# A change to a kernel

A Trainium2 kernel in raw Bass. Each change is traced through the code before it is run; then its result is given, and at the end why.

## The inputs

The reference program's inputs, by name, type and shape:

~~~text
x: float32 [2, 256, 64, 64]
L0_conv_qkv_w: float32 [768, 256]
L0_conv_height_rel: float32 [127, 64]
L0_conv_width_rel: float32 [127, 64]
L0_ffn_gate_w: float32 [256, 8]
L0_ffn_gate_b: float32 [8]
L0_ffn_w1: float32 [8, 256, 1024]
L0_ffn_b1: float32 [8, 1024]
L0_ffn_w2: float32 [8, 1024, 256]
L0_ffn_b2: float32 [8, 256]
~~~

## The kernel

This version passes the check below. Parts that the changes do not touch are left out, as marked.

~~~python
import concourse.bass as bass
from concourse import mybir
from contextlib import ExitStack
F32 = mybir.dt.float32
F16 = mybir.dt.float16
I32 = mybir.dt.int32
U32 = mybir.dt.uint32
ALU = mybir.AluOpType
ACT = mybir.ActivationFunctionType
AX = mybir.AxisListType
P = 128
BATCH, C, SIDE = 2, 256, 64
TOK = SIDE * SIDE
HEADS, DH = 4, 64
KC = C // P
NT = TOK // P
QB = 512
NB = TOK // QB
SUB = QB // P
ROWS = QB // SIDE
UNITS = TOK // (2 * P)
NBUF = 4
VW = 2 * DH + 1
WIN = 2 * SIDE - 1
WINP = SIDE - 1 + P
EXPERTS, FF, CAP = 8, 1024, 1280
TT = BATCH * NT
# ... lines 28 to 33 stand in the diff
SHIFT = 7.0
POOL_UNITS = UNITS // 4
VEC_UNITS = UNITS - POOL_UNITS
HALVES = 2 * UNITS
AHEAD = 8
U_CHAIN = 12
def halves_in(u, more, more2):
# ... lines 41 to 47 left out
assert VEC_UNITS % 2 == 0
assert AHEAD + 2 * U_CHAIN == HALVES and UNITS == 16
SG = 8
NSG = NT // SG
NG4 = 4
START = 1
def wait_apart(eng, sem, count, passed):
# ... lines 55 to 61 stand in the diff
        return ctx.enter_context(nc.semaphore(name))
    XN = sb("XN", [P, KC, TOK], F32)
    T = sb("T", [P, NT, C], F32)
    V = sb("V", [P, HEADS, NT, VW + 1], F16)
    VS = sb("VS", [P, NT, VW + 1], F16)
    QA = sb("QA", [P, TOK], F16)
# ... lines 68 to 72 left out
    PH = sb("PH", [P, NBUF, 2, QB], F16)
# ... lines 74 to 78 left out
    RELH = sb("RELH", [DH, 2, WINP], F16)
    RELL = sb("RELL", [DH, 2, WINP], F16)
# ... lines 81 to 88 left out
    WB = sb("WB", [DH, 2, 2 * P], F16)
# ... lines 90 to 104 left out
    SP = ctx.enter_context(nc.psum_tensor("SP", [P, 4, 512], F32))
# ... lines 106 to 117 left out
    GB = sb("GB", [P, EXPERTS], F32)
    IE = sb("IE", [P, EXPERTS], F32)
    IDS = sb("IDS", [P, TT], I32)
    LG = sb("LG", [P, NT, EXPERTS], F32)
    CNT = sb("CNT", [P, EXPERTS], F32)
# ... lines 123 to 129 stand in the diff
    CUM = PFF[:, 5 * NT * EXPERTS:6 * NT * EXPERTS].rearrange("p (e t) -> p e t", e=EXPERTS)
    RTAB = sb("RTAB", [P, 10, NT], F32)
    RNAMES = ("max", "sum", "prob", "code", "pos", "kept", "rel", "rel2", "slot", "w")
    def R_(name):
        return RTAB[:, RNAMES.index(name), :]
    s_passed = sem("s_passed")
    s_zero = sem("s_zero")
# ... lines 137 to 146 left out
    s_ones = sem("s_ones")
    s_rel = sem("s_rel")
    s_t = sem("s_t")
    s_wh = sem("s_wh")
# ... lines 151 to 189 left out
    s_td = sem("s_td")
    s_xd = [sem(f"s_xd{i}") for i in range(2)]
    NCONST = 11
    with nc.Block() as block:
        @block.sync
        def _(sp):
            sp.dma_start(REL[:, 0, 0:WIN], hrt).then_inc(s_const, 16)
            sp.dma_start(REL[:, 1, 0:WIN], wrt).then_inc(s_const, 16)
            sp.dma_start(WV[:], wv.rearrange("(k p) n -> p k n", p=P)).then_inc(s_const, 16)
            sp.dma_start(KA[DH:P, :], onehots[0]).then_inc(s_const, 16)
            sp.dma_start(KB[DH:P, :], onehots[0]).then_inc(s_const, 16)
            sp.dma_start(KCC[DH:P, :], onehots[1]).then_inc(s_const, 16)
            sp.dma_start(IDF[:], ident_h).then_inc(s_const, 16)
            sp.dma_start(GW[:], gate_w.rearrange("(k p) e -> p k e", p=P)).then_inc(s_const, 16)
            sp.dma_start(UT[:], utri).then_inc(s_const, 16)
# ... lines 205 to 214 stand in the diff
                    sp.wait_ge(s_qkl, START + (b * HEADS + h) * NB)
# ... lines 216 to 228 stand in the diff
        def _(pool):
            nc.gpsimd.memset(ONEH[:], 1.0)
            nc.gpsimd.memset(REL[:, :, WIN:WINP], 0.0)
            nc.gpsimd.memset(EPS6[:], 1e-6)
            nc.gpsimd.memset(EPS5[:], 1e-5)
            nc.gpsimd.memset(V[:, :, :, DH:DH + 1], S16)
# ... lines 235 to 243 stand in the diff
                    pool.wait_ge(s_dup, b * HEADS + h + 1)
                    wait_apart(pool, s_r, START + n, s_passed)
                    win = bass.ds(j * (-ROWS) + (SIDE - ROWS), 2 * SIDE)
                    nc.gpsimd.tensor_copy(WB[:, 0, 0:2 * SIDE], RELH[:, 0, win])
                    nc.gpsimd.tensor_copy(WB[:, 1, 0:2 * SIDE], RELL[:, 0, win])
                    nc.gpsimd.tensor_copy(QS[:, 0, :], QA[0:DH, bass.ds(j * QB, QB)])
                    nc.gpsimd.tensor_copy(QS[:, 1, :], QC[0][0:DH, bass.ds(j * QB, QB)]).then_inc(s_win, 1)
                def low_units(n, lo, hi):
                    for i in range(lo, hi):
                        wait_apart(pool, s_e, n * UNITS + 4 * i + 4 + NBUF, s_passed)
                        nc.gpsimd.tensor_tensor(PL[:, 3, :, :], PFP[:], PH[:, 3, :, :], ALU.subtract).then_inc(s_plp, 1)
                with pool.Fori(0, HEADS) as h:
                    n0 = (b * HEADS + h) * NB
                    windows(h, n0, 0)
                    with pool.Fori(0, NB - 1) as j:
                        low_units(n0 + j, 0, 2)
                        windows(h, n0 + j + 1, j + 1)
                        low_units(n0 + j, 2, POOL_UNITS)
                    low_units(n0 + NB - 1, 0, POOL_UNITS)
                wait_apart(pool, s_slots, START + b + 1, s_passed)
                for t in range(NT):
                    nc.gpsimd.indirect_dma_start(slot_tab, bass.IndirectOffsetOnAxis(ap=SCAT[:, t:t + 1], axis=0),
                                                 IDW[:, t, :], None, bounds_check=SLOTS - 1, oob_is_err=False)\
                      .then_inc(s_sc, 16)
                pool.wait_ge(s_sc, (b + 1) * (NT * 16))
                pool.sem_inc(s_scd, 1)
            pool.wait_ge(s_sc, TT * 16)
        @block.tensor
        def _(pe):
            mm = nc.tensor.matmul
# ... lines 274 to 287 left out
            def add_values(n, u):
# ... lines 289 to 294 left out
                for ns in range(SUB):
                    out = PV[:, ns // 2, (ns % 2) * VW:(ns % 2 + 1) * VW]
                    for i in range(2):
                        t = 2 * u + i
                        first = t == 0 and ns % 2 == 0
# ... lines 300 to 318 left out
            def height_minus_max(n):
# ... lines 320 to 323 left out
                for r in range(ROWS):
                    hi, lo = (WB[:, i, ROWS - 1 - r:ROWS - 1 - r + SIDE] for i in range(2))
# ... lines 326 to 331 left out
            for s, credit in ((s_e, NBUF), (s_pl, NBUF), (s_pv, NBUF), (s_mxr, 2)):
                pe.sem_inc(s, credit)
            for s in (s_qkl, s_td, s_lge, s_rhl, s_pvs, s_out, s_te, s_rwl, s_r, s_diag, s_lg, s_scd, s_slots, s_plp, *s_xd):
                pe.sem_inc(s, START)
            pe.wait_ge(s_ones, 1)
            pe.wait_ge(s_const, NCONST * 16)
            pe.wait_ge(s_rel, 3)
            with pe.Fori(0, BATCH) as b:
                wait_apart(pe, s_slots, START + b, s_passed)
# ... lines 341 to 361 left out
                with pe.Fori(0, HEADS) as h:
# ... lines 363 to 372 left out
                    for g in range(NB):
                        wait_apart(pe, s_rwl, START + hh * NB + max(g - 3, 0), s_passed)
                        for w in range(ROWS):
                            col = g * ROWS + w
                            hi, lo = (t[:, 1, SIDE - 1 - col:2 * SIDE - 1 - col] for t in (RELH, RELL))
# ... lines 378 to 443 left out
                mm(SP[:, 1, 0:NT * EXPERTS], ONE[:], oh, start=True, stop=True).then_inc(s_cnt, 1)
        @block.scalar
        def _(act):
            A = nc.scalar.activation
            def exp_unit(n, buf_unit):
# ... lines 449 to 451 left out
                if by_pool(buf_unit):
                    wait_apart(act, s_plp, START + n * POOL_UNITS + buf_unit // 4, s_passed)
# ... lines 454 to 457 left out
                src = SP[:, 2 * (buf_unit % 2):2 * (buf_unit % 2) + 2, :]
                A(PH[:, buf_unit % NBUF, :, :], src, ACT.Exp, scale=1.0 / (S16 * S16))
                A(pf, src, ACT.Exp, scale=1.0 / (S16 * S16)).then_inc(s_e, 1)
            def height_high(n, j):
                wait_apart(act, s_r, START + n + 1, s_passed)
# ... lines 463 to 465 left out
            def diagonal(n):
                act.wait_ge(s_rel, 3)
                act.wait_ge(s_r, START + n)
                wait_apart(act, s_mneg, n + 1, s_passed)
                for ns in range(SUB):
                    last = A(DIAG[:, ns, :], IDH[:], ACT.Copy, scale=MNEG[:, ns:ns + 1])
                last.then_inc(s_diag, 1)
            act.wait_ge(s_const, NCONST * 16)
# ... lines 474 to 480 stand in the diff
                    A(RSTD[:, g * SG:(g + 1) * SG], MV[:, g * SG:(g + 1) * SG, 1], ACT.Sqrt,
                      bias=(EPS5 if phase else EPS6)[:]).then_inc(s_ts, 1)
                root(0, 0)
                root(0, 1)
                def value_high(i):
# ... lines 486 to 490 left out
                for t in range(NT):
# ... lines 492 to 494 left out
                    A(XN[:, :, t * P:(t + 1) * P], SP[:, t % 4, 0:C].rearrange("p (k n) -> p k n", k=KC), ACT.Copy).then_inc(s_te, 1)
# ... lines 496 to 499 left out
                with act.Fori(0, HEADS) as h:
                    hh = b * HEADS + h
                    for c in range(NB):
# ... lines 503 to 505 left out
                        A(KA[0:DH, col], SP[DH:P, c % 4, :], ACT.Copy, scale=QK).then_inc(s_qkh, 1)
                    for g in range(NB):
                        act.wait_ge(s_rw, hh * NB + g + 1)
                        A(QA[DH:P, :].rearrange("p (h w) -> p w h", w=SIDE)[:, g * ROWS:(g + 1) * ROWS, :],
                          SP[0:DH, g % 4, :].rearrange("p (w h) -> p w h", w=ROWS), ACT.Copy).then_inc(s_rwh, 1)
                    n0 = hh * NB
                    A(VS[:, :, 0:VW], V[:, bass.ds(h, 1), :, 0:VW].rearrange("p o t v -> p (o t) v"), ACT.Copy)
                    for i in range(2):
                        wait_apart(act, s_xd[i], START + b * (NT // NG4 // 2 * 16), s_passed)
                    A(QBf[0:DH, :], QA[0:DH, :], ACT.Copy)
                    A(KCC[0:DH, :], KA[0:DH, :], ACT.Copy)
                    wait_apart(act, s_qkl, START + (hh + 1) * NB, s_passed)
                    A(QC[1][0:DH, :], QC[0][0:DH, :], ACT.Copy).then_inc(s_dup, 1)
# ... lines 519 to 540 left out
                for t in range(NT):
# ... lines 542 to 545 left out
                    A(XTT[:, t % 4, :], SP[:, t % 4, 0:C], ACT.Copy).then_inc(s_te, 1)
                act.wait_ge(s_sh, b + 1)
                A(EX[:], LG[:], ACT.Exp).then_inc(s_ex, 1)
        @block.vector
        def _(dve):
            def low_unit(n, buf_unit):
# ... lines 552 to 554 left out
                nc.vector.tensor_tensor(PL[:, buf_unit % NBUF, :, :], PF[:, vec_index(buf_unit) % 2, :, :], PH[:, buf_unit % NBUF, :, :],
                                        ALU.subtract).then_inc(s_pl, 1)
# ... lines 557 to 560 left out
            def row_maximum(n):
# ... lines 562 to 565 left out
                nc.vector.scalar_tensor_tensor(G2[64:P], rh[64:P, :, 0:SIDE], S16, G[64:P], ALU.mult, ALU.add).then_inc(s_g2, 1)
# ... lines 567 to 570 left out
                nc.vector.tensor_scalar(MNEG[:], MROW[:], -1.0 / S16, S16 * SHIFT, ALU.mult, ALU.add).then_inc(s_mneg, 1)
# ... lines 572 to 580 left out
            with dve.Fori(0, BATCH) as b:
# ... lines 582 to 622 left out
                with dve.Fori(0, HEADS) as h:
                    hh = b * HEADS + h
                    for c in range(NB):
# ... lines 626 to 629 left out
                        nc.vector.scalar_tensor_tensor(KB[0:DH, col], SP[DH:P, c % 4, :], QK, KA[0:DH, col], ALU.mult,
                                                       ALU.subtract).then_inc(s_qkl, 1)
                    for g in range(NB):
# ... lines 633 to 635 left out
                        nc.vector.tensor_tensor(wide(QBf), SP[0:DH, g % 4, :].rearrange("p (w h) -> p w h", w=ROWS), wide(QA),
                                                ALU.subtract).then_inc(s_rwl, 1)
# ... lines 638 to 650 left out
                    def attention_out(n, j):
                        dve.wait_ge(s_pvs, START + n + 1)
                        nc.vector.reciprocal(PVR[:], PVS[:, :, DH]).then_inc(s_pvr, 1)
                        nc.vector.tensor_tensor(PVO[:], PVS[:, :, 0:DH], PVS[:, :, DH + 1:VW], ALU.add).then_inc(s_pvo, 1)
# ... lines 655 to 685 left out
                nc.vector.tensor_copy(LG[:].rearrange("p t e -> p (t e)"), MX[:, 0, 0:NT * EXPERTS]).then_inc(s_lge, 1)
                steps = [0]
                NSTEPS = 18
                def link(ins):
                    ins.then_inc(s_v, 1)
                    steps[0] += 1
                    wait_apart(dve, s_v, b * NSTEPS + steps[0], s_passed)
# ... lines 693 to 696 left out
                V_ = nc.vector
                wait_apart(dve, s_lge, START + b + 1, s_passed)
# ... lines 699 to 701 left out
                V_.tensor_copy(R_("pos"), R_("max")).then_inc(s_sh, 1)
                link(V_.scalar_tensor_tensor(CA[:], LG[:], 0.0, per_tile(IE[:]), ALU.is_ge, ALU.mult))
                link(V_.tensor_reduce(R_("code"), CA[:], AX.X, ALU.max))
                V_.tensor_tensor(OH[:], CA[:], wide(R_("code")), ALU.is_equal).then_inc(s_oh, 1)
                wait_apart(dve, s_ex, b + 1, s_passed)
                link(V_.tensor_reduce(R_("sum"), EX[:], AX.X, ALU.add))
                V_.reciprocal(R_("prob"), R_("sum"))
                wait_apart(dve, s_cnt, b + 1, s_passed)
# ... lines 710 to 718 left out
                link(V_.tensor_scalar(R_("kept"), R_("pos"), float(CAP), None, ALU.is_lt))
                link(V_.scalar_tensor_tensor(R_("rel"), R_("code"), -float(CAP), R_("pos"), ALU.mult, ALU.add))
                link(V_.tensor_tensor(R_("rel2"), R_("rel"), R_("kept"), ALU.mult))
                link(V_.tensor_scalar(R_("slot"), R_("rel2"), float(SLOTS), None, ALU.add))
                link(V_.tensor_tensor(R_("w"), R_("prob"), R_("kept"), ALU.mult))
                wait_apart(dve, s_scd, START + b, s_passed)
# ... lines 725 to 797 stand in the diff
    s_h = sem("e_hidden")
# ... lines 799 to 884 stand in the diff
                def hidden(c):
                    t0, nt = CHUNKS[c]
                    sl = slice(t0 * P, (t0 + nt) * P)
# ... lines 888 to 958 stand in the diff
                        wait_apart(act, s_h, m * HU + g + 1, s_passed)
                        src = HP[:, g % 3, 0:nt * P]
                        bias = B1[:, bass.ds(m, 1), f]
# ... lines 962 to 995 stand in the diff
                        g = c * KF + f
# ... lines 997 to 1009 stand in the diff
                          .then_inc(s_y1, 1)
                        w = SLOT[:, bass.ds(n, 1), 1].bitcast(F32)
                        wait_apart(dve, s_y1, n + 1, s_passed)
                        V_.tensor_scalar(YP_[:], YT[:], w, 0.0, ALU.mult, ALU.max)
                        V_.tensor_scalar(YN_[:], YT[:], w, 0.0, ALU.mult, ALU.min).then_inc(s_y2, 1)
                        wait_apart(dve, s_y2, n + 1, s_passed)
                        V_.tensor_scalar(MP[:], YP_[:], FMAX, None, ALU.is_gt)
                        V_.tensor_scalar(MN[:], YN_[:], -FMAX, None, ALU.is_lt).then_inc(s_y3, 1)
                        wait_apart(dve, s_y3, n + 1, s_passed)
# ... lines 1019 to 1092 stand in the diff
    from concourse.bass_utils import run_bass_kernel_spmd
    nc = bacc.Bacc("TRN2", target_bir_lowering=False, num_devices=1)
    x = np.asarray(inputs["x"]).reshape(BATCH, C, TOK)
    qkv = np.asarray(inputs["L0_conv_qkv_w"])
    heads = qkv.reshape(3, HEADS, DH, C)
# ... lines 1098 to 1100 left out
    arrays = {
# ... lines 1102 to 1109 left out
        "iota_e": np.tile(np.arange(EXPERTS, 0, -1, dtype=np.float32), (P, 1)),
# ... lines 1111 to 1127 left out
~~~

## The check

Each version is built for the chip and then run in the instruction-level simulator with its race detector on. The run must end, and the outputs must be finite and agree with the reference within bounds. A version can fail by a data race, a semaphore race, a deadlock, NaN or inf, wrong values, a read of memory that it has not written, or a refusal by the build. The simulator fills memory that was never written with NaN and refuses most reads of bytes that still belong to an earlier tile. The race detector takes semaphore waits and drains, with what follows from them, as order. Queue order serves between TensorE's matmuls and transposes, except in the row-tile case below; on another engine it does not order a compute instruction's write after an earlier compute instruction's read, whatever the distance. It also counts as data races, when nothing orders them, two engines on one PSUM bank and 32-partition quadrant, reads included; two matmuls from different row tiles of one tiling mode into one bank and quadrant; and two Pool instructions in which different Q7 cores both read or both write the same 16 partitions, the cores being counted from each operand's start partition. A wait on an engine's compute instruction covers its earlier compute instructions. Most reads of SBUF or PSUM bytes last written under another tensor's name are refused, padding included.

## Change 1, to the kernel above

~~~diff
--- before.py
+++ after.py
@@ -28,6 +28,7 @@
 ST = CAP // P
 SLOTS = EXPERTS * CAP
 KF = FF // P
+NONE = 1 << 20
 CHUNKS = [(0, 4), (4, 3), (7, 3)]
 S16 = 16.0
 QK = S16 * DH ** -0.5
@@ -55,7 +56,7 @@
     eng.wait_ge(sem, count)
     eng.sem_inc(passed, 1)
 def attention_and_norm(nc, ctx, xt, whead, wv, hrt, wrt, onehots, ident_h, utri, iota_e, gate_w, gate_b, t_dram, xn_dram,
-                       slot_tab, y_dram, GATH):
+                       slot_tab, out):
     def sb(name, shape, dt):
         return ctx.enter_context(nc.sbuf_tensor(name, shape, dt))
     def sem(name):
@@ -123,7 +124,7 @@
     ONES_T = sb("ONES_T", [P, NT], F32)
     SCAT = sb("SCAT", [P, NT], I32)
     IDW = sb("IDW", [P, NT, 2], I32)
-    ZERO = PH[:].rearrange("p a b n -> p (a b n)").bitcast(I32)[:, 1024:1024 + C]
+    EMPTY = PH[:].rearrange("p a b n -> p (a b n)").bitcast(I32)[:, 0:2 * SLOTS // P]
     PFF = PF[:].rearrange("p a b n -> p (a b n)")
     EX, CA, OH, TOTS, POS = (PFF[:, i * NT * EXPERTS:(i + 1) * NT * EXPERTS].rearrange("p (t e) -> p t e", e=EXPERTS)
                              for i in range(5))
@@ -205,10 +206,9 @@
             sp.dma_start(GB[:], gate_b.partition_broadcast(P)).then_inc(s_const, 16)
             sp.dma_start(IE[:], iota_e).then_inc(s_const, 16)
             sp.wait_ge(s_ones, 1)
-            sp.dma_start(slot_tab.rearrange("(p t) w -> p (t w)", p=P), ZERO[:, 0:2 * SLOTS // P]).then_inc(s_zero, 16)
-            sp.dma_start(y_dram[SLOTS:SLOTS + 1, :], ZERO[0:1, :].bitcast(F32)).then_inc(s_zero, 16)
+            sp.dma_start(slot_tab.rearrange("(p t) w -> p (t w)", p=P), EMPTY).then_inc(s_zero, 16)
             with sp.Fori(0, BATCH) as b:
-                wait_apart(sp, s_td, START + b * 16, s_passed)
+                wait_apart(sp, s_td, START + b * 32, s_passed)
                 sp.wait_ge(s_lge, START + b)
                 sp.dma_start(T[:], xt[bass.ds(b, 1)].rearrange("o (t p) c -> p (o t) c", p=P)).then_inc(s_t, 16)
                 with sp.Fori(0, HEADS) as h:
@@ -216,13 +216,14 @@
                     sp.dma_start(WH[:], whead[bass.ds(h, 1)].rearrange("o (k p) n -> p (o k) n", p=P)).then_inc(s_wh, 16)
                 sp.wait_ge(s_out, START + (b + 1) * (HEADS * NB))
                 sp.dma_start(t_dram[bass.ds(b * NT, NT)].rearrange("t p c -> p t c"), T[:]).then_inc(s_td, 16)
+                sp.dma_start(out[bass.ds(b * NT, NT)].rearrange("t p c -> p t c"), T[:]).then_inc(s_td, 16)
                 for g in range(NT // NG4):
                     sp.wait_ge(s_tn, (b * 2 + 1) * NT + (g + 1) * NG4)
                     half = XNT[:, (g % 2) * NG4:(g % 2 + 1) * NG4, :]
                     sp.dma_start(xn_dram[bass.ds(b * NT + g * NG4, NG4)].rearrange("t p c -> p t c"), half)\
                       .then_inc(s_xd[g % 2], 16)
-            sp.wait_ge(s_td, START + BATCH * 16)
-            sp.wait_ge(s_zero, 32)
+            sp.wait_ge(s_td, START + BATCH * 32)
+            sp.wait_ge(s_zero, 16)
             for i in range(2):
                 sp.wait_ge(s_xd[i], START + BATCH * (NT // NG4 // 2) * 16)
         @block.gpsimd
@@ -235,9 +236,11 @@
             nc.gpsimd.memset(ONE[:], 1.0)
             nc.gpsimd.memset(ONES_T[:], 1.0)
             nc.gpsimd.memset(CNT[:], 0.0)
-            nc.gpsimd.memset(ZERO, 0).then_inc(s_ones, 1)
+            slots = EMPTY.rearrange("p (t w) -> p t w", w=2)
+            nc.gpsimd.memset(slots[:, :, 1], 0)
+            nc.gpsimd.memset(slots[:, :, 0], NONE).then_inc(s_ones, 1)
             nc.gpsimd.iota(IDS[:], [[P, TT]], channel_multiplier=1).then_inc(s_ids, 1)
-            pool.wait_ge(s_zero, 32)
+            pool.wait_ge(s_zero, 16)
             with pool.Fori(0, BATCH) as b:
                 def windows(h, n, j):
                     pool.wait_ge(s_rel, 3)
@@ -474,7 +477,7 @@
             act.wait_ge(s_ones, 1)
             A(RELH[:], REL[:], ACT.Copy).then_inc(s_rel, 1)
             A(IDH[:], IDF[:], ACT.Copy).then_inc(s_rel, 1)
-            act.wait_ge(s_zero, 32)
+            act.wait_ge(s_zero, 16)
             with act.Fori(0, BATCH) as b:
                 def root(phase, g):
                     act.wait_ge(s_mv, (b * 2 + phase) * NSG + g + 1)
@@ -725,73 +728,84 @@
                 dve.wait_ge(s_ids, 1)
                 V_.tensor_copy(SCAT[:], R_("slot"))
                 V_.tensor_copy(IDW[:, :, 0], IDS[:, bass.ds(b * NT, NT)])
-                V_.tensor_copy(IDW[:, :, 1].bitcast(F32), R_("w"))
-                link(V_.tensor_copy(GATH[:, bass.ds(b * NT, NT)], R_("slot")))
+                link(V_.tensor_copy(IDW[:, :, 1].bitcast(F32), R_("w")))
                 V_.tensor_copy(R_("rel"), R_("w")).then_inc(s_slots, 1)
                 assert steps[0] == NSTEPS
 def build(nc, xt, whead, wv, hrt, wrt, onehots, ident, utri, iota_e, gate_w, gate_b, w1, b1, w2, b2, out):
     t_dram = nc.dram_tensor("t_dram", [TT, P, C], F32, kind="Internal").ap()
     xn_dram = nc.dram_tensor("xn_dram", [TT, P, C], F32, kind="Internal").ap()
     slot_tab = nc.dram_tensor("slot_tab", [SLOTS, 2], I32, kind="Internal").ap()
-    y_dram = nc.dram_tensor("y_dram", [SLOTS + 1, C], F32, kind="Internal").ap()
-    with ExitStack() as keep:
-        GATH = keep.enter_context(nc.sbuf_tensor("GATH", [P, TT], I32))
-        with ExitStack() as ctx:
-            attention_and_norm(nc, ctx, xt, whead, wv, hrt, wrt, onehots, ident, utri, iota_e, gate_w, gate_b, t_dram,
-                               xn_dram, slot_tab, y_dram, GATH)
-        with ExitStack() as ctx:
-            experts(nc, ctx, ident, w1, b1, w2, b2, xn_dram, slot_tab, y_dram)
-        with ExitStack() as ctx:
-            combine(nc, ctx, GATH, y_dram, t_dram, out)
-def experts(nc, ctx, ident, w1, b1, w2, b2, xn_dram, slot_tab, y_dram):
+    with ExitStack() as ctx:
+        attention_and_norm(nc, ctx, xt, whead, wv, hrt, wrt, onehots, ident, utri, iota_e, gate_w, gate_b, t_dram,
+                           xn_dram, slot_tab, out)
+    with ExitStack() as ctx:
+        experts(nc, ctx, ident, w1, b1, w2, b2, xn_dram, t_dram, slot_tab, out)
+def experts(nc, ctx, ident, w1, b1, w2, b2, xn_dram, t_dram, slot_tab, out):
     XS, WS, HS = 16.0, 256.0, 16.0
-    NXG = 5
+    NY = 5
     NPC = 8
     PIECE = KC * FF // NPC
     FMAX = 3.4028234663852886e38
-    def sbx(name, shape, dt):
+    NCH = len(CHUNKS)
+    HU = NCH * KF
+    SPLIT_AT = {(3 * q) // 2: q for q in range(2 * NPC)}
+    TURN_AT = {0: 0, 2: 1, 4: 2, 6: 3, 8: 4, 16: 5, 18: 6, 20: 7, 22: 8}
+    LAST_TURN = ST - 1
+    POOL_PIECES = (1, 4, 7, 10, 13)
+    VEC_PIECES = tuple(q for q in range(2 * NPC) if q not in POOL_PIECES)
+    NVP, NPP = len(VEC_PIECES), len(POOL_PIECES)
+    VEC_W1, POOL_W1 = (len([q for q in pieces if q < NPC]) for pieces in (VEC_PIECES, POOL_PIECES))
+    assert len(TURN_AT) == ST - 1 and max(SPLIT_AT) < HU
+    def sb(name, shape, dt):
         return ctx.enter_context(nc.sbuf_tensor(name, shape, dt))
     def sem(name):
         return ctx.enter_context(nc.semaphore(name))
-    ID = sbx("ID", [P, P], F32)
-    SLOT = sbx("SLOT", [P, SLOTS // P, 2], I32)
-    YT = sbx("YT", [P, C], F32)
-    YP_ = sbx("YP_", [P, C], F32)
-    YN_ = sbx("YN_", [P, C], F32)
-    MP = sbx("MP", [P, C], I32)
-    MN = sbx("MN", [P, C], I32)
-    LIM = sbx("LIM", [P, 2, C], F32)
+    ID = sb("ID", [P, P], F32)
+    SLOT = sb("SLOT", [P, SLOTS // P, 2], I32)
+    FROM = sb("FROM", [P, SLOTS // P], I32)
+    XC = sb("XC", [P, 2, ST], I32)
+    TC = sb("TC", [P, ST], I32)
+    OC = sb("OC", [P, ST], I32)
+    XG = sb("XG", [P, ST, C], F32)
+    TG = sb("TG", [P, ST, C], F32)
+    XTH = sb("XTH", [P, 2, KC, CAP], F16)
+    XTL = sb("XTL", [P, 2, KC, CAP], F16)
+    W1F = sb("W1F", [P, KC * FF], F32)
+    W2F = sb("W2F", [P, KF * C], F32)
+    W1P = [sb(f"W1P{i}", [P, 2, KC * FF], F16) for i in range(2)]
+    W2P = [sb(f"W2P{i}", [P, 2, KF * C], F16) for i in range(2)]
+    B1F = sb("B1F", [P, EXPERTS, KF], F32)
+    B1 = sb("B1", [P, EXPERTS, KF], F32)
+    B2 = sb("B2", [P, EXPERTS, C], F32)
+    HH = sb("HH", [P, NCH, KF, 512], F16)
+    HL = sb("HL", [P, NCH, KF, 512], F16)
+    HF = sb("HF", [P, 2, 512], F32)
+    YT = sb("YT", [P, C], F32)
+    YP_ = sb("YP_", [P, C], F32)
+    YN_ = sb("YN_", [P, C], F32)
+    MP = sb("MP", [P, C], I32)
+    MN = sb("MN", [P, C], I32)
+    LIM = sb("LIM", [P, 2, C], F32)
+    YS = sb("YS", [P, NY, C], F32)
+    OS = sb("OS", [P, NY, C], F32)
     PS = ctx.enter_context(nc.psum_tensor("PS", [P, 8, 512], F32))
     TRP, HP, YP = PS[:, 0:2, :], PS[:, 2:5, :], PS[:, 5:8, :]
+    s_passed = sem("e_passed")
     s_lim = sem("e_lim")
     s_idx = sem("e_slots")
-    s_y1 = sem("e_y_bias")
-    s_y2 = sem("e_y_parts")
-    s_y3 = sem("e_y_masks")
-    s_y4 = sem("e_y_limits")
-    W1F = sbx("W1F", [P, KC * FF], F32)
-    W2F = sbx("W2F", [P, KF * C], F32)
-    W1P = [sbx(f"W1P{i}", [P, 2, KC * FF], F16) for i in range(2)]
-    W2P = [sbx(f"W2P{i}", [P, 2, KF * C], F16) for i in range(2)]
-    B1F = sbx("B1F", [P, EXPERTS, KF], F32)
-    B1 = sbx("B1", [P, EXPERTS, KF], F32)
-    B2 = sbx("B2", [P, EXPERTS, C], F32)
-    SLOTC = sbx("SLOTC", [P, 2, ST], I32)
-    XG = sbx("XG", [P, NXG, C], F32)
-    XTH = sbx("XTH", [P, 2, KC, CAP], F16)
-    XTL = sbx("XTL", [P, 2, KC, CAP], F16)
-    HH = sbx("HH", [P, 3, KF, 512], F16)
-    HL = sbx("HL", [P, 3, KF, 512], F16)
-    HF = sbx("HF", [P, 2, 512], F32)
-    YS = sbx("YS", [P, NXG, C], F32)
-    s_passed = sem("e_passed")
+    s_from = sem("e_from")
     s_b = sem("e_bias")
     s_b1 = sem("e_bias_scaled")
-    s_w = sem("e_weights")
+    s_w1 = sem("e_w1")
+    s_w2 = sem("e_w2")
     s_wh = sem("e_w_high")
     s_wl = sem("e_w_low")
-    s_xg = [sem(f"e_gathered{i}") for i in range(NXG)]
-    s_ic = sem("e_index")
+    s_wlp = sem("e_w_low_pool")
+    s_ws = sem("e_w_scaled")
+    s_xc = sem("e_x_index")
+    s_oc = sem("e_out_index")
+    s_xg = [sem(f"e_gathered{i}") for i in range(ST)]
+    s_tg = [sem(f"e_residual{i}") for i in range(ST)]
     s_xt = sem("e_turned")
     s_xh = sem("e_x_high")
     s_xl = sem("e_x_low")
@@ -799,86 +813,143 @@
     s_hh = sem("e_h_high")
     s_hl = sem("e_h_low")
     s_y = sem("e_y")
+    s_y1 = sem("e_y_bias")
+    s_y2 = sem("e_y_parts")
+    s_y3 = sem("e_y_masks")
+    s_y4 = sem("e_y_limits")
     s_ye = sem("e_y_out")
-    s_yd = [sem(f"e_y_dram{i}") for i in range(NXG)]
-    NCH = len(CHUNKS)
-    HU = NCH * KF
+    s_add = sem("e_added")
+    s_od = [sem(f"e_out_dram{i}") for i in range(NY)]
     with nc.Block() as block:
         def each_expert(eng, body):
             with eng.Fori(0, EXPERTS // 2 - 1) as i:
-                body(i * 2, 0, True)
-                body(i * 2 + 1, 1, True)
-            body(EXPERTS - 2, 0, True)
-            body(EXPERTS - 1, 1, False)
+                body(i * 2, 0, True, True)
+                body(i * 2 + 1, 1, True, True)
+            body(EXPERTS - 2, 0, True, False)
+            body(EXPERTS - 1, 1, False, False)
+        def piece(par, q):
+            src, dst = (W1F, W1P[par]) if q < NPC else (W2F, W2P[par])
+            sl = slice((q % NPC) * PIECE, (q % NPC + 1) * PIECE)
+            return src[:, sl], dst[:, 1, sl], dst[:, 0, sl]
         @block.sync
         def _(sp):
             sp.dma_start(SLOT[:], slot_tab.rearrange("(t p) w -> p t w", p=P)).then_inc(s_idx, 16)
+            def load_w1(m):
+                sp.dma_start(W1F[:].rearrange("p (k f) -> p k f", k=KC),
+                             w1[bass.ds(m, 1)].rearrange("o (k p) f -> p (o k) f", p=P)).then_inc(s_w1, 16)
+            def load_w2(m):
+                sp.dma_start(W2F[:].rearrange("p (k c) -> p k c", k=KF),
+                             w2[bass.ds(m, 1)].rearrange("o (k p) c -> p (o k) c", p=P)).then_inc(s_w2, 16)
+            load_w1(0)
+            load_w2(0)
             sp.dma_start(ID[:], ident).then_inc(s_b, 16)
             sp.dma_start(B1F[:], b1).then_inc(s_b, 16)
             sp.dma_start(B2[:], b2.rearrange("e c -> (e c)").partition_broadcast(P).rearrange("p (e c) -> p e c", c=C))\
               .then_inc(s_b, 16)
-            def load(m):
-                sp.dma_start(W1F[:].rearrange("p (k f) -> p k f", k=KC), w1[m].rearrange("(k p) f -> p k f", p=P)).then_inc(s_w, 16)
-                sp.dma_start(W2F[:].rearrange("p (k c) -> p k c", k=KF), w2[m].rearrange("(k p) c -> p k c", p=P)).then_inc(s_w, 16)
             def load_next(m):
-                sp.wait_ge(s_wl, START + m * (2 * NPC))
-                sp.dma_start(W1F[:].rearrange("p (k f) -> p k f", k=KC),
-                             w1[bass.ds(m, 1)].rearrange("o (k p) f -> p (o k) f", p=P)).then_inc(s_w, 16)
-                sp.dma_start(W2F[:].rearrange("p (k c) -> p k c", k=KF),
-                             w2[bass.ds(m, 1)].rearrange("o (k p) c -> p (o k) c", p=P)).then_inc(s_w, 16)
-            def stores(m, lo, hi):
-                for s in range(lo, hi):
-                    sp.wait_ge(s_ye, START + m * ST + s + 1)
-                    sp.dma_start(y_dram[bass.ds(m * CAP + s * P, P), :], YS[:, s % NXG, :]).then_inc(s_yd[s % NXG], 16)
-            load(0)
-            load_next(1)
-            def body(m, par, more):
-                stores(m, 0, CHUNKS[0][1])
-                if more and not (isinstance(m, int) and m + 2 >= EXPERTS):
-                    load_next(m + 2)
-                stores(m, CHUNKS[0][1], ST)
-            each_expert(sp, body)
-            for i in range(NXG):
-                sp.wait_ge(s_yd[i], START + EXPERTS * (ST // NXG) * 16)
+                wait_apart(sp, s_wl, START + m * NVP + VEC_W1, s_passed)
+                wait_apart(sp, s_wlp, START + m * NPP + POOL_W1, s_passed)
+                load_w1(m + 1)
+                wait_apart(sp, s_wl, START + (m + 1) * NVP, s_passed)
+                wait_apart(sp, s_wlp, START + (m + 1) * NPP, s_passed)
+                load_w2(m + 1)
+            with sp.Fori(0, EXPERTS - 1) as m:
+                load_next(m)
         @block.gpsimd
         def _(pool):
             xn = xn_dram.rearrange("t p c -> (t p) c")
-            def gathers(m, par):
-                wait_apart(pool, s_xt, m * ST, s_passed)
-                nc.gpsimd.tensor_copy(SLOTC[:, par, :], SLOT[:, bass.ds(m * ST, ST), 0]).then_inc(s_ic, 1)
-                wait_apart(pool, s_ic, m + 1, s_passed)
-                for s in range(ST):
-                    wait_apart(pool, s_xt, m * ST + s + 1, s_passed)
-                    nc.gpsimd.indirect_dma_start(XG[:, s % NXG, :], None, xn,
-                                                 bass.IndirectOffsetOnAxis(ap=SLOTC[:, par, s:s + 1], axis=0),
-                                                 bounds_check=TT * P - 1, oob_is_err=False).then_inc(s_xg[s % NXG], 16)
+            tt = t_dram.rearrange("t p c -> (t p) c")
+            rows_out = out.rearrange("t p c -> (t p) c")
+            def split_low(m, par, q):
+                wait_apart(pool, s_wh, m * (2 * NPC) + q + 1, s_passed)
+                src, lo, hi = piece(par, q)
+                nc.gpsimd.tensor_scalar(src, src, WS, None, ALU.mult).then_inc(s_ws, 1)
+                wait_apart(pool, s_ws, m * NPP + POOL_PIECES.index(q) + 1, s_passed)
+                nc.gpsimd.tensor_tensor(lo, src, hi, ALU.subtract).then_inc(s_wlp, 1)
+            def take_index(m, par):
+                nc.gpsimd.tensor_copy(XC[:, par, :], FROM[:, bass.ds(m * ST, ST)]).then_inc(s_xc, 1)
+                wait_apart(pool, s_xc, m + 1, s_passed)
+            def gather(m, par, s):
+                wait_apart(pool, s_xt, m * ST + s + 1, s_passed)
+                nc.gpsimd.indirect_dma_start(XG[:, s, :], None, xn, bass.IndirectOffsetOnAxis(ap=XC[:, par, s:s + 1], axis=0),
+                                             bounds_check=TT * P - 1, oob_is_err=False).then_inc(s_xg[s], 16)
+            def residual(s):
+                nc.gpsimd.indirect_dma_start(TG[:, s, :], None, tt, bass.IndirectOffsetOnAxis(ap=TC[:, s:s + 1], axis=0),
+                                             bounds_check=TT * P - 1, oob_is_err=False).then_inc(s_tg[s], 16)
+            def finish(m, s):
+                wait_apart(pool, s_tg[s], (m + 1) * 16, s_passed)
+                if s >= NY:
+                    wait_apart(pool, s_od[s % NY], m * (ST // NY * 16) + 16, s_passed)
+                wait_apart(pool, s_ye, START + m * ST + s + 1, s_passed)
+                nc.gpsimd.tensor_tensor(OS[:, s % NY, :], YS[:, s % NY, :], TG[:, s, :], ALU.add).then_inc(s_add, 1)
+                wait_apart(pool, s_add, m * ST + s + 1 + NY, s_passed)
+                nc.gpsimd.indirect_dma_start(rows_out, bass.IndirectOffsetOnAxis(ap=OC[:, s:s + 1], axis=0), OS[:, s % NY, :],
+                                             None, bounds_check=TT * P - 1, oob_is_err=False).then_inc(s_od[s % NY], 16)
             nc.gpsimd.memset(LIM[:, 0], 10000.0)
             nc.gpsimd.memset(LIM[:, 1], -10000.0).then_inc(s_lim, 1)
-            pool.wait_ge(s_idx, 16)
-            with pool.Fori(0, EXPERTS // 2) as i:
-                gathers(i * 2, 0)
-                gathers(i * 2 + 1, 1)
+            pool.wait_ge(s_from, 1)
+            take_index(0, 0)
+            for s in range(ST):
+                gather(0, 0, s)
+            for q in POOL_PIECES:
+                split_low(0, 0, q)
+            take_index(1, 1)
+            for s in range(ST):
+                gather(1, 1, s)
+            def body(m, par, more, more2):
+                def split(q):
+                    if more:
+                        split_low(m + 1, 1 - par, q)
+                def gathers(lo, hi):
+                    if more2:
+                        for s in range(lo, hi):
+                            gather(m + 2, par, s)
+                nc.gpsimd.tensor_copy(TC[:], FROM[:, bass.ds(m * ST, ST)])
+                nc.gpsimd.tensor_copy(OC[:], SLOT[:, bass.ds(m * ST, ST), 0]).then_inc(s_oc, 1)
+                if more2:
+                    wait_apart(pool, s_xt, (m + 1) * ST + ST, s_passed)
+                    take_index(m + 2, par)
+                wait_apart(pool, s_oc, m + 1, s_passed)
+                for s in range(ST // 2):
+                    residual(s)
+                split(1)
+                for s in range(ST // 2, ST):
+                    residual(s)
+                split(4)
+                gathers(0, 5)
+                split(7)
+                split(10)
+                for s in range(0, 4):
+                    finish(m, s)
+                split(13)
+                gathers(5, 9)
+                for s in range(4, 7):
+                    finish(m, s)
+                gathers(9, 10)
+                for s in range(7, ST):
+                    finish(m, s)
+                for i in range(NY):
+                    wait_apart(pool, s_od[i], (m + 1) * (ST // NY * 16), s_passed)
+            each_expert(pool, body)
         @block.tensor
         def _(pe):
             mm = nc.tensor.matmul
-            pe.sem_inc(s_xt, NXG)
+            pe.sem_inc(s_xt, ST)
             pe.sem_inc(s_y, ST)
             pe.sem_inc(s_hh, 3)
-            for s in (s_wl, s_xl, s_ye, s_hl, *s_yd):
+            pe.sem_inc(s_add, NY)
+            for s in (s_wl, s_wlp, s_xl, s_ye, s_hl):
                 pe.sem_inc(s, START)
             pe.wait_ge(s_b, 48)
-            def body(m, par, more):
-                def turn(mt, lo, hi):
-                    for s in range(lo, hi):
-                        pe.wait_ge(s_xg[s % NXG], (mt * (ST // NXG) + s // NXG + 1) * 16)
-                        pe.wait_ge(s_xl, START + mt * ST + max(s - 1, 0))
-                        for k in range(KC):
-                            last = nc.tensor.transpose(TRP[:, s % 2, k * P:(k + 1) * P], XG[:, s % NXG, k * P:(k + 1) * P], ID[:])
-                        last.then_inc(s_xt, 1)
-                if isinstance(m, str):
-                    turn(0, 0, ST)
-                    return
-                pe.wait_ge(s_wl, START + (m + 1) * (2 * NPC))
+            def turn(mt, s):
+                pe.wait_ge(s_xg[s], (mt + 1) * 16)
+                pe.wait_ge(s_xl, START + mt * ST + max(s - 1, 0))
+                for k in range(KC):
+                    last = nc.tensor.transpose(TRP[:, s % 2, k * P:(k + 1) * P], XG[:, s, k * P:(k + 1) * P], ID[:])
+                last.then_inc(s_xt, 1)
+            def body(m, par, more, more2):
+                pe.wait_ge(s_wl, START + (m + 1) * NVP)
+                pe.wait_ge(s_wlp, START + (m + 1) * NPP)
                 pe.wait_ge(s_xl, START + (m + 1) * ST)
                 w1p = W1P[par][:].rearrange("p a (k f) -> p a k f", k=KC)
                 w2p = W2P[par][:].rearrange("p a (k c) -> p a k c", k=KF)
@@ -888,71 +959,54 @@
                     for f in range(KF):
                         g = c * KF + f
                         pe.wait_ge(s_hh, m * HU + g + 1)
-                        out = HP[:, g % 3, 0:nt * P]
+                        to = HP[:, g % 3, 0:nt * P]
                         fs = slice(f * P, (f + 1) * P)
                         for k in range(KC):
-                            mm(out, w1p[:, 0, k, fs], XTH[:, par, k, sl], start=(k == 0), stop=False)
-                            mm(out, w1p[:, 1, k, fs], XTH[:, par, k, sl], start=False, stop=False)
-                            last = mm(out, w1p[:, 0, k, fs], XTL[:, par, k, sl], start=False, stop=(k == KC - 1))
+                            mm(to, w1p[:, 0, k, fs], XTH[:, par, k, sl], start=(k == 0), stop=False)
+                            mm(to, w1p[:, 1, k, fs], XTH[:, par, k, sl], start=False, stop=False)
+                            last = mm(to, w1p[:, 0, k, fs], XTL[:, par, k, sl], start=False, stop=(k == KC - 1))
                         last.then_inc(s_h, 1)
+                        if more and g in TURN_AT:
+                            turn(m + 1, TURN_AT[g])
                 def rows(c):
                     t0, nt = CHUNKS[c]
                     pe.wait_ge(s_hl, START + m * HU + (c + 1) * KF)
                     for t in range(nt):
                         s = t0 + t
-                        if s >= 3:
-                            pe.wait_ge(s_ye, START + m * ST + s - 2)
-                        else:
-                            pe.wait_ge(s_ye, START + m * ST)
-                        out = YP[:, s % 3, 0:C]
+                        pe.wait_ge(s_ye, START + m * ST + max(s - 2, 0))
+                        to = YP[:, s % 3, 0:C]
+                        hs = slice(t * P, (t + 1) * P)
                         for f in range(KF):
-                            hs = slice(t * P, (t + 1) * P)
-                            mm(out, HH[:, c, f, hs], w2p[:, 0, f, :], start=(f == 0), stop=False)
-                            mm(out, HH[:, c, f, hs], w2p[:, 1, f, :], start=False, stop=False)
-                            last = mm(out, HL[:, c, f, hs], w2p[:, 0, f, :], start=False, stop=(f == KF - 1))
+                            mm(to, HH[:, c, f, hs], w2p[:, 0, f, :], start=(f == 0), stop=False)
+                            mm(to, HH[:, c, f, hs], w2p[:, 1, f, :], start=False, stop=False)
+                            last = mm(to, HL[:, c, f, hs], w2p[:, 0, f, :], start=False, stop=(f == KF - 1))
                         last.then_inc(s_y, 1)
                 hidden(0)
                 hidden(1)
                 rows(0)
-                if more:
-                    turn(m + 1, 0, ST // 2)
                 hidden(2)
                 rows(1)
                 if more:
-                    turn(m + 1, ST // 2, ST)
+                    turn(m + 1, LAST_TURN)
                 rows(2)
-            body("first", 0, True)
+            for s in range(ST):
+                turn(0, s)
             each_expert(pe, body)
-        def piece(buf, par, part, q):
-            src, dst = (W1F, W1P[par]) if q < NPC else (W2F, W2P[par])
-            sl = slice((q % NPC) * PIECE, (q % NPC + 1) * PIECE)
-            return src[:, sl], dst[:, part, sl]
         @block.scalar
         def _(act):
             A = nc.scalar.activation
             def split_high(m, par, q):
-                act.wait_ge(s_w, (m + 1) * 32)
+                act.wait_ge(s_w1 if q < NPC else s_w2, (m + 1) * 16)
                 act.wait_ge(s_y, m * ST)
-                src, dst = piece(None, par, 0, q)
-                A(dst, src, ACT.Copy, scale=WS).then_inc(s_wh, 1)
-            act.wait_ge(s_b, 48)
-            A(B1[:], B1F[:], ACT.Copy, scale=HS).then_inc(s_b1, 1)
-            act.wait_ge(s_b1, 1)
-            def body(m, par, more):
-                if isinstance(m, str):
-                    turned(0, 0, 0, ST)
-                else:
-                    hidden_of(m, par, more)
-            def turned(mt, par, lo, hi):
-                for s in range(lo, hi):
-                    act.wait_ge(s_xt, mt * ST + s + 1 + NXG)
-                    A(XTH[:, par, :, s * P:(s + 1) * P], TRP[:, s % 2, 0:C].rearrange("p (k n) -> p k n", k=KC), ACT.Copy,
-                      scale=XS).then_inc(s_xh, 1)
-            def hidden_of(m, par, more):
+                src, _, hi = piece(par, q)
+                A(hi, src, ACT.Copy, scale=WS).then_inc(s_wh, 1)
+            def turned(mt, par, s):
+                act.wait_ge(s_xt, mt * ST + s + 1 + ST)
+                A(XTH[:, par, :, s * P:(s + 1) * P], TRP[:, s % 2, 0:C].rearrange("p (k n) -> p k n", k=KC), ACT.Copy,
+                  scale=XS).then_inc(s_xh, 1)
+            def body(m, par, more, more2):
                 for c in range(NCH):
                     t0, nt = CHUNKS[c]
-                    if c == 2 and more:
-                        turned(m + 1, 1 - par, 0, ST // 2)
                     act.wait_ge(s_y, m * ST + t0 + nt)
                     for f in range(KF):
                         g = c * KF + f
@@ -962,34 +1016,34 @@
                         A(HH[:, c, f, 0:nt * P], src, ACT.Relu, bias=bias, scale=HS / (XS * WS))
                         wait_apart(act, s_hl, START + m * HU + max(g - 1, 0), s_passed)
                         A(HF[:, g % 2, 0:nt * P], src, ACT.Relu, bias=bias, scale=HS / (XS * WS)).then_inc(s_hh, 1)
-                        if more and g < 2 * NPC:
-                            split_high(m + 1, 1 - par, g)
+                        if more and g in SPLIT_AT:
+                            split_high(m + 1, 1 - par, SPLIT_AT[g])
+                        if more and g in TURN_AT:
+                            turned(m + 1, 1 - par, TURN_AT[g])
                 if more:
-                    turned(m + 1, 1 - par, ST // 2, ST)
+                    turned(m + 1, 1 - par, LAST_TURN)
+            act.wait_ge(s_b, 48)
+            A(B1[:], B1F[:], ACT.Copy, scale=HS).then_inc(s_b1, 1)
+            act.wait_ge(s_b1, 1)
             for q in range(2 * NPC):
                 split_high(0, 0, q)
-            body("first", 0, True)
+            for s in range(ST):
+                turned(0, 0, s)
             each_expert(act, body)
         @block.vector
         def _(dve):
             V_ = nc.vector
             def split_low(m, par, q):
+                if q in POOL_PIECES:
+                    return
                 dve.wait_ge(s_wh, m * (2 * NPC) + q + 1)
-                src, lo = piece(None, par, 1, q)
-                _, hi = piece(None, par, 0, q)
+                src, lo, hi = piece(par, q)
                 V_.scalar_tensor_tensor(lo, src, WS, hi, ALU.mult, ALU.subtract).then_inc(s_wl, 1)
-            for q in range(2 * NPC):
-                split_low(0, 0, q)
-            def body(m, par, more):
-                def turned(mt, p2, lo, hi):
-                    for s in range(lo, hi):
-                        dve.wait_ge(s_xh, mt * ST + s + 1)
-                        V_.scalar_tensor_tensor(XTL[:, p2, :, s * P:(s + 1) * P],
-                                                TRP[:, s % 2, 0:C].rearrange("p (k n) -> p k n", k=KC), XS,
-                                                XTH[:, p2, :, s * P:(s + 1) * P], ALU.mult, ALU.subtract).then_inc(s_xl, 1)
-                if isinstance(m, str):
-                    turned(0, 0, 0, ST)
-                    return
+            def turned(mt, par, s):
+                dve.wait_ge(s_xh, mt * ST + s + 1)
+                V_.scalar_tensor_tensor(XTL[:, par, :, s * P:(s + 1) * P], TRP[:, s % 2, 0:C].rearrange("p (k n) -> p k n", k=KC),
+                                        XS, XTH[:, par, :, s * P:(s + 1) * P], ALU.mult, ALU.subtract).then_inc(s_xl, 1)
+            def body(m, par, more, more2):
                 def low(c):
                     t0, nt = CHUNKS[c]
                     for f in range(KF):
@@ -997,13 +1051,14 @@
                         dve.wait_ge(s_hh, m * HU + g + 1 + 3)
                         V_.tensor_tensor(HL[:, c, f, 0:nt * P], HF[:, g % 2, 0:nt * P], HH[:, c, f, 0:nt * P],
                                          ALU.subtract).then_inc(s_hl, 1)
-                        if more and g < 2 * NPC:
-                            split_low(m + 1, 1 - par, g)
+                        if more and g in SPLIT_AT:
+                            split_low(m + 1, 1 - par, SPLIT_AT[g])
+                        if more and g in TURN_AT:
+                            turned(m + 1, 1 - par, TURN_AT[g])
                 def rows(c):
                     t0, nt = CHUNKS[c]
                     for s in range(t0, t0 + nt):
                         dve.wait_ge(s_y, m * ST + s + 1 + ST)
-                        dve.wait_ge(s_yd[s % NXG], START + (m * (ST // NXG) + s // NXG) * 16)
                         n = m * ST + s
                         V_.scalar_tensor_tensor(YT[:], YP[:, s % 3, 0:C], 1.0 / (HS * WS),
                                                 B2[:, bass.ds(m, 1), :].rearrange("p o c -> p (o c)"), ALU.mult, ALU.add)\
@@ -1019,74 +1074,25 @@
                         V_.copy_predicated(YP_[:], MP[:], LIM[:, 0])
                         V_.copy_predicated(YN_[:], MN[:], LIM[:, 1]).then_inc(s_y4, 1)
                         dve.wait_ge(s_y4, n + 1)
-                        V_.tensor_tensor(YS[:, s % NXG, :], YP_[:], YN_[:], ALU.add).then_inc(s_ye, 1)
+                        dve.wait_ge(s_add, n + 1)
+                        V_.tensor_tensor(YS[:, s % NY, :], YP_[:], YN_[:], ALU.add).then_inc(s_ye, 1)
                 low(0)
                 low(1)
                 rows(0)
-                if more:
-                    turned(m + 1, 1 - par, 0, ST // 2)
                 low(2)
                 rows(1)
                 if more:
-                    turned(m + 1, 1 - par, ST // 2, ST)
+                    turned(m + 1, 1 - par, LAST_TURN)
                 rows(2)
+            dve.wait_ge(s_idx, 16)
+            V_.tensor_scalar(FROM[:], SLOT[:, :, 0], TT * P - 1, None, ALU.min).then_inc(s_from, 1)
+            for q in range(2 * NPC):
+                split_low(0, 0, q)
+            for s in range(ST):
+                turned(0, 0, s)
             dve.wait_ge(s_b, 48)
-            dve.wait_ge(s_idx, 16)
             dve.wait_ge(s_lim, 1)
-            body("first", 0, True)
             each_expert(dve, body)
-def combine(nc, ctx, GATH, y_dram, t_dram, out):
-    GRP = 4
-    NG = TT // GRP
-    NBF = 4
-    def sb(name, shape, dt):
-        return ctx.enter_context(nc.sbuf_tensor(name, shape, dt))
-    def sem(name):
-        return ctx.enter_context(nc.semaphore(name))
-    Y = sb("Y", [P, NBF, GRP, C], F32)
-    TX = sb("TX", [P, NBF, GRP, C], F32)
-    GATHC = sb("GATHC", [P, NBF, GRP], I32)
-    s_g = [sem(f"c_rows{i}") for i in range(NBF)]
-    s_t = [sem(f"c_t{i}") for i in range(NBF)]
-    s_o = [sem(f"c_out{i}") for i in range(NBF)]
-    s_passed = sem("c_passed")
-    s_ic = sem("c_index")
-    s_f = sem("c_final")
-    with nc.Block() as block:
-        @block.sync
-        def _(sp):
-            for s in (*s_o, s_f):
-                sp.sem_inc(s, START)
-            with sp.Fori(0, NG // NBF) as i:
-                for b in range(NBF):
-                    sp.wait_ge(s_o[b], START + i * 16)
-                    sp.dma_start(TX[:, b], t_dram[bass.ds((i * NBF + b) * GRP, GRP)].rearrange("t p c -> p t c")).then_inc(s_t[b], 16)
-        @block.scalar
-        def _(act):
-            with act.Fori(0, NG // NBF) as i:
-                for b in range(NBF):
-                    act.wait_ge(s_f, START + i * NBF + b + 1)
-                    act.dma_start(out[bass.ds((i * NBF + b) * GRP, GRP)].rearrange("t p c -> p t c"), TX[:, b]).then_inc(s_o[b], 16)
-            for b in range(NBF):
-                act.wait_ge(s_o[b], START + NG // NBF * 16)
-        @block.gpsimd
-        def _(pool):
-            with pool.Fori(0, NG // NBF) as i:
-                for b in range(NBF):
-                    wait_apart(pool, s_f, START + i * NBF + max(b + 1 - NBF, 0), s_passed)
-                    nc.gpsimd.tensor_copy(GATHC[:, b, :], GATH[:, bass.ds((i * NBF + b) * GRP, GRP)]).then_inc(s_ic, 1)
-                    wait_apart(pool, s_ic, i * NBF + b + 1, s_passed)
-                    for g in range(GRP):
-                        nc.gpsimd.indirect_dma_start(Y[:, b, g, :], None, y_dram,
-                                                     bass.IndirectOffsetOnAxis(ap=GATHC[:, b, g:g + 1], axis=0),
-                                                     bounds_check=SLOTS, oob_is_err=False).then_inc(s_g[b], 16)
-        @block.vector
-        def _(dve):
-            with dve.Fori(0, NG // NBF) as i:
-                for b in range(NBF):
-                    dve.wait_ge(s_g[b], (i + 1) * (16 * GRP))
-                    dve.wait_ge(s_t[b], (i + 1) * 16)
-                    nc.vector.tensor_tensor(TX[:, b], TX[:, b], Y[:, b], ALU.add).then_inc(s_f, 1)
 def kernel(**inputs):
     import numpy as np
     import concourse.bacc as bacc
~~~

### Trace

1. Hunks in order.
- `NONE`; the signature takes `out`.
- `ZERO` becomes `EMPTY`, I32 columns 0:160 of `PH`; the `y_dram` zero store goes, and `s_zero` drops to 16.
- `T` is also stored to `out`; `s_td` becomes 32 per batch.
- Two strided Pool memsets fill `EMPTY`.
- `GATH` goes and its `link` moves to the `IDW` weight copy; `combine` is removed.
- `experts` gains `FROM`, `XC`, `TC`, `OC`, a ten-deep `XG`, `TG` and `OS`, and `s_w1`/`s_w2`, `s_wlp`, `s_ws`, `s_tg`, `s_add`, `s_od`.
- Weight splits are shared between Vector and Pool; turns are interleaved by `TURN_AT`; Pool adds and scatters into `out`.

2. `EMPTY`: 2*10240/128 = 160 words, matching `p (t w)` with t=80. The memsets write disjoint words, `s_ones` sits on the later one, and SP waits for it. Act and Pool wait `s_zero` 16, the full count of the only DMA. Whether hidden lines alias the first part of `PH` cannot be read.

3. `s_td`: two DMAs per batch read `T`; reloading waits START+32 for b=1, and the end waits START+64. Both must land in full before either wait passes. Hidden waits on `s_td`, if any, are not visible. In the router, one `link` replaces one `link`, so 18 steps still hold, and `IDW` is complete before `s_slots`.

4. Indices: an empty slot holds 1048576. `FROM` takes the minimum with 8191; the Trainium skill's VectorE page gives fp32 arithmetic exact below 2^24, so both values are exact. Every `XG` and `TG` row is thus filled from a written DRAM row. `OC` keeps 1048576, beyond bound 8191, so empty rows are dropped. Each token has one slot, so scatter rows are unique; dropped tokens keep the `T` written earlier to `out`.

5. Space in `experts`, bytes per partition: small tables 1632, `XG`+`TG` 20480, `XTH`+`XTL` 20480, `W1F`+`W2F` 16384, pairs 32768, biases 8704, `HH`+`HL` 49152, `HF` 4096, row work 7168, `YS`+`OS` 10240. The total is 171104, far below 208 KiB. PSUM keeps its 8 banks.

6. Is `OS`, `YS` or `TG` overwritten early? For n=0..4 Vector's `s_add` wait n+1 is met by credit 5; n=5 needs 6, the add of row 0, which read `YS` slot 0. For s=5, Pool waits `s_od[0]` at m*32+16, the earlier scatter from that slot. Each body ends with all `s_od` at (m+1)*32, and every scatter followed a wait on its add, so `TG`, `OC` and `TC` are free for the next expert. One DMA is in flight per `s_tg`, `s_od` and `s_xg`.

7. Turns: turn s waits `s_xl` START+10mt+max(s-1,0), so for s=2 index 0 has left bank 0. Act writes `XTH` after `s_xt`, Vector follows `s_xh`; neighbours use the other bank. Gather m+2 of slot s waits `s_xt` (m+2)*10+s+1, which with credit 10 means expert m+1's turn s has read `XG`. `XC[par]` is rewritten only after expert m's turns.

8. Can Pool block the loop? At m=0: residuals, splits 1 and 4 (Act g=1, 6), gathers 0..4 (turns at g≤8), splits 7 and 10 (g=10, 15), finishes 0..3. PE and Vector reach `rows(0)` without any new add. Split 13 comes at g=19, after `rows(0)`; rows 5 and 6 need adds 0 and 1, already made. Row 9 needs add 4, made in the second finish group, before `finish` 7. For m=7 no split or gather runs. No cycle appears.

9. Weight splits: `POOL_PIECES` 1, 4, 7, 10, 13 give NVP=11, NPP=5, VEC_W1=5, POOL_W1=3. Pool scales `src` in place after `s_wh`, so after Act's read; Vector uses other pieces. PE waits 1+11 and 1+5, both complete totals. The data order closes.

10. Is each semaphore wait met by one set of increments? `s_wl` has two sources: PE's `pe.sem_inc(s, START)` and Vector's `.then_inc(s_wl, 1)`. The old waits were at START+16k; for expert 0 that is 17, one credit plus all sixteen pieces, and the seventeenth piece needs PE's work. The new SP wait at m=0 is `START + m * NVP + VEC_W1` = 6.

11. Can Vector reach 6 without the credit? Its preamble runs 11 pieces in a row. The sixth is q=8; it waits `s_wh` 9. Act supplies that after `s_b`, `s_b1`, `s_w1`, `s_w2` 16 and `act.wait_ge(s_y, m * ST)`, which is 0 at m=0. SP issues both loads before its wait. Nothing in that chain comes from PE. So 6 is met by the PE credit plus five pieces, or by six pieces alone; no line orders the credit against the sixth piece.

12. `s_wlp` repeats it: the wait is 1+3=4 and Pool's preamble makes five increments. Pool does wait on `s_xt`, but PE's `sem_inc(s_xt, ST)` precedes the `s_wlp` credit, so that wait does not order the credit. Trip m=1 waits 17 and 9; those increments follow PE's expert 0 work, so only the first trip is exposed.

13. Other credits: the first `s_xl`, `s_ye`, `s_hl`, `s_hh` and `s_add` increments follow PE work issued after its credits, and `s_xt` and `s_y` come from PE alone. Those close.

14. Weighing: values, space and progress hold on the printed lines. What stands out is the partial wait on two-source counters at SP's first `load_next`. Data would survive either way, since six pieces include the five needed, yet the check's rule names a wait that different increments can meet. The forecast is a semaphore race there, with doubt over whether the detector sees a credit that in practice lands early.

Verdict before the run: it fails with a semaphore race (chance of passing: 40 in 100).

### Result

The version failed with a semaphore race.

~~~text
SemaphoreRace: DVE (I-10337) increments semaphore 167:e_w_low from 6 to 7 and is not ordered after SP (I-5926)'s wait for it >= 6, which can be met by PE (I-7125) (incremented it to 1) and also by this update: on hardware the wait may pass after either.
~~~

## Trying a fix

Steps 10 to 12 found it: SP's wait for 6 on `e_low`'s counter `e_w_low` counts PE's credit, while DVE's sixth piece raises 6 to 7 unordered with that credit. No wait needs the credit; `s_wl` and `s_wlp` must each keep one source.

~~~diff
--- before.py
+++ after.py
@@ -848,9 +848,9 @@
               .then_inc(s_b, 16)
             def load_next(m):
-                wait_apart(sp, s_wl, START + m * NVP + VEC_W1, s_passed)
-                wait_apart(sp, s_wlp, START + m * NPP + POOL_W1, s_passed)
+                wait_apart(sp, s_wl, m * NVP + VEC_W1, s_passed)
+                wait_apart(sp, s_wlp, m * NPP + POOL_W1, s_passed)
                 load_w1(m + 1)
-                wait_apart(sp, s_wl, START + (m + 1) * NVP, s_passed)
-                wait_apart(sp, s_wlp, START + (m + 1) * NPP, s_passed)
+                wait_apart(sp, s_wl, (m + 1) * NVP, s_passed)
+                wait_apart(sp, s_wlp, (m + 1) * NPP, s_passed)
                 load_w2(m + 1)
             with sp.Fori(0, EXPERTS - 1) as m:
@@ -939,5 +939,5 @@
             pe.sem_inc(s_hh, 3)
             pe.sem_inc(s_add, NY)
-            for s in (s_wl, s_wlp, s_xl, s_ye, s_hl):
+            for s in (s_xl, s_ye, s_hl):
                 pe.sem_inc(s, START)
             pe.wait_ge(s_b, 48)
@@ -949,6 +949,6 @@
                 last.then_inc(s_xt, 1)
             def body(m, par, more, more2):
-                pe.wait_ge(s_wl, START + (m + 1) * NVP)
-                pe.wait_ge(s_wlp, START + (m + 1) * NPP)
+                pe.wait_ge(s_wl, (m + 1) * NVP)
+                pe.wait_ge(s_wlp, (m + 1) * NPP)
                 pe.wait_ge(s_xl, START + (m + 1) * ST)
                 w1p = W1P[par][:].rearrange("p a (k f) -> p a k f", k=KC)
~~~

Only Vector then raises `s_wl` and only Pool `s_wlp`, so each later increment follows those a wait counted. SP's first waits become 5 and 3, the W1 pieces of each engine; PE's become 11 and 5. All six waits lose one together, so no wait is left short. The other credits are ordered through PE's work. The remaining risk is a second fault that the race hid, such as in the gathers or the scatter into `out`. Chance of passing: 83 in 100.

The patched version passed the check.

The pass confirms that the ambiguous count is gone, and the patch cures it: each counter keeps one source and six thresholds fall by one. No order is added, and no overlap or part of the change is given up. The patched version was not run on a chip. The half for `s_wlp` was never run alone, so its need is unproven. The cause's "`e_low`'s counter" is wrong: no such name is printed, and `s_wl` is `e_w_low`. Nor must each counter keep one source: the rule would also be met if Vector's sixth piece and Pool's fourth were ordered after PE's credits.

## Why change 1 failed

The rule comes from the detector: an increment that a wait did not count, but that can meet it in place of a counted one, must be ordered after the wait, or after the increments that the wait counted. Before the change the wait took the credit and a whole expert's pieces, and the next piece lay behind PE's work, which follows the credit. The partial count `VEC_W1` took that protection away.

By the code the chip would not be harmed: the Trainium skill's PSUM page calls the VectorE and GpSimdE queues strict FIFO, so a sixth Vector increment implies Vector's five W1 pieces and a fourth Pool increment implies Pool's three, and `load_w1` overwrites `W1F` safely either way.

The trace in hindsight. The forecast was right. Steps 10 and 11 decided it and hold.

Step 12's second exposed counter, `s_wlp`, is likely real; the patched version drops its credit too, so no run tested it alone. Step 2 left aliasing of `PH` open and step 3 left hidden `s_td` waits open. The patched version keeps those lines, so its pass settles both for the checker, as it does the progress argument of step 8. The doubt in step 14 about a credit "that in practice lands early" is settled: the detector reports the race although the credit had already landed.

To carry over. When two engines raise one semaphore, as with a start credit and a count of pieces, check for each wait, and again when its threshold is lowered, that every increment it does not count is ordered after the wait or after the increments it counts; dropping a credit that no wait needs, and lowering every threshold with it, removes that doubt.
